# State-space sequence layer followed by a routed top-two mixture of experts

A Trainium2 kernel in raw Bass, and a series of changes to it. Each change is traced through the code, then its result is given.

The kernel runs a gated state-space layer over 128-token tiles and a top-two expert feed-forward over blocks of gathered rows, all in one program with a separate instruction stream per engine. `weave` calls each engine's `iteration` for t from 0 to NT, so that tile t, the output of earlier tiles and two or three expert blocks are interleaved. PE writes eight PSUM banks that are shared by role: bank[2] and bank[3] for keys, queries, scores and y, bank[4] and bank[5] for h1 and h3, bank[6] and bank[7] for turned blocks and expert outputs. ACT and DVE read those banks into SBUF, and Pool gathers, weighs and stores rows. Order between engines, and between dependent instructions of one engine other than PE's matmuls, comes from counted semaphores, with `again` leaving out a wait whose count is not above zero.

## The inputs

The reference program's inputs, by name, type and shape:

~~~text
L0_attn_u: float32 [4, 512, 128]
L0_attn_W_in: float32 [128, 812]
L0_attn_W_out: float32 [256, 128]
L0_attn_dt_bias: float32 [4]
L0_attn_B_bias: float32 [4, 128]
L0_attn_C_bias: float32 [4, 128]
L0_attn_B_norm_w: float32 [128]
L0_attn_C_norm_w: float32 [128]
L0_attn_D: float32 [4]
L0_ffn_Wr: float32 [128, 16]
L0_ffn_br: float32 [16]
L0_ffn_W1: float32 [16, 128, 512]
L0_ffn_W3: float32 [16, 128, 512]
L0_ffn_W2: float32 [16, 512, 128]
L0_ffn_gamma: float32 [16, 128]
L0_ffn_beta: float32 [16, 128]
~~~

## The kernel

This version passes the check below. Parts that the changes do not touch are left out, as marked.

~~~python
import concourse.bass as bass
from concourse import mybir
from contextlib import ExitStack
def build(nc, A_u, A_Win, A_Wout, A_dtb, A_Bb, A_Cb, A_Bw, A_Cw, A_D, A_Wr, A_br, A_W1, A_W3, A_W2,
          A_gamma, A_beta, A_out):
    fp32, bf16, fp16, i32 = mybir.dt.float32, mybir.dt.bfloat16, mybir.dt.float16, mybir.dt.int32
    ALU = mybir.AluOpType
    ACT = mybir.ActivationFunctionType
    X = mybir.AxisListType.X
    P = 128
    NBATCH, SEQ, DM = A_u.shape
    NT = NBATCH * SEQ // P
    TB = SEQ // P
    T = NT * P
    NH, DS = A_Bb.shape
    DI = A_Wout.shape[0]
    HD = DI // NH
    NA = (A_Win.shape[1] - 2 * DI - 2 * DS - 3 * NH)
    NE, _, F = A_W1.shape
    FC = F // P
    TOPK = 2
    NQ = TOPK * NT
    ZX, BC = 2 * DI, 2 * DS
    NARROW = 3 * NH + NA + NE
    WIDE = ZX + BC
    H = P // 2
    HALVES = (TOPK * T - NE) // H + NE
    NFULL = TOPK * T // P
    NMIX = NE // 2
    assert HALVES - 2 * NFULL <= 2 * NMIX
    NB = NFULL + NMIX
    NU = NFULL + 2 * NMIX
    DUMP = 1 + TOPK * T
    NRES = DUMP + NB * P
    SETS = 4
    HALF = 3
    SLOTS = 2 * HALF
    FIVE, MIXED = 5, 2
    assert T <= 2048 and NA == 32
    assert NB == FIVE * NMIX and 2 * NB == FIVE * NT
    PRE = 8480
    RESTS = 7
    WARM = 6
    WARM_ROUTING = 3
    ARMS = (4, 5, 7)
    THETA = (4, 5, 7, 3)
    ARMS_READ = (7, 8, 6, 0)
    CUT = (0, 1, 3, 2)
    Z_BANKS = (6, 7, 2, 3, 4, 5, 6, 7)
    EPS = 1e-5
    A_FLOOR = 1e-4
    SUMMED = 8
    ROWS = ((8, 10), (10, 12), (12, 14), (14, 16))
    MAGIC = 1.5 * 2.0 ** 23
    INV_2PI = 0.15915494309189535
    TWO_PI = 6.2831845
    HALF_PI = 1.5707963267948966
    TINY = 1e-37
    NEG = -1e30
    xn_dram = nc.dram_tensor("xn_dram", [T, DM], fp32, kind="Internal").ap()
    l_dram = nc.dram_tensor("l_dram", [NT, NH * P], fp32, kind="Internal").ap()
    e_dram = nc.dram_tensor("e_dram", [NT, NH * P], fp32, kind="Internal").ap()
    res_dram = nc.dram_tensor("res_dram", [NRES, DM], fp32, kind="Internal").ap()
    ctx = ExitStack()
    with ctx:
        def sb(name, shape, dt=fp32):
            return ctx.enter_context(nc.sbuf_tensor(name, shape, dt))
        def sem(name):
            return ctx.enter_context(nc.semaphore(name))
        def sems(name, n):
            return [sem(f"{name}{j}") for j in range(n)]
        bank = [ctx.enter_context(nc.psum_tensor(f"bank{i}", [P, 512], fp32)) for i in range(8)]
# ... lines 73 to 214 left out
        v_neg = scratch([P, NB])
        v_min = scratch([P, NB])
        v_emp = scratch([P, NB])
        v_row = scratch([P, NB])
        both_h = scratch([P, NT, NE], bf16)
        lane_h = (kqT[:, :, :].rearrange("p q c -> p (q c)").bitcast(fp16).rearrange("p (t l) -> p t l", l=P),
                  flat_rot.bitcast(fp16).rearrange("p (t l) -> p t l", l=P))
        row_h = blk[:, :, :].rearrange("p s d -> p (s d)")[:, 0:NQ * NB // 2].bitcast(fp16)\
            .rearrange("p (q b) -> p q b", b=NB)
        cut_ = [kq[:, q, :, :].rearrange("p h n -> p (h n)") for q in range(2)]
        assert used[0] <= PRE, used[0]
        x_in = sems("x_in", NBATCH)
        win_in, small_in, rest_in, xn_out, l_out = (sem(n) for n in (
            "win_in", "small_in", "rest_in", "xn_out", "l_out"))
        e_out = sem("e_out")
        l_in, e_in = sems("l_in", len(ROWS)), sems("e_in", 2)
        consts_set, later_set, pool_step, dve_step, act_step = (sem(n) for n in (
            "consts_set", "later_set", "pool_step", "dve_step", "act_step"))
        var_ready, rstd_ready, xnA_ready, xnV_ready, xnT_psum, xnT_ready, nar_psum, nar_ready = (sem(n) for n in (
            "var_ready", "rstd_ready", "xnA_ready", "xnV_ready", "xnT_psum", "xnT_ready", "nar_psum", "nar_ready"))
        spt_ready, spe_ready, spu_ready, spl_ready, spr_ready, bete_ready, bet1_ready = (sem(n) for n in (
            "spt_ready", "spe_ready", "spu_ready", "spl_ready", "spr_ready", "bete_ready", "bet1_ready"))
        adt_ready, L_psum, L_exp, L_copied, lrow_ready, erow_ready, bet_ready, betn_psum, omb_ready, turns_ready, theta_psum, theta_ready = (
            sem(n) for n in ("adt_ready", "L_psum", "L_exp", "L_copied", "lrow_ready", "erow_ready", "bet_ready", "betn_psum", "omb_ready",
                             "turns_ready", "theta_psum", "theta_ready"))
        top_in, top_out, both_ready, pos_psum, hot_ready, perm_psum, expert_ready, expert_psum, dtp_ready = (sem(n) for n in (
            "top_in", "top_out", "both_ready", "pos_psum", "hot_ready", "perm_psum", "expert_ready", "expert_psum",
            "dtp_ready"))
        pos_used, gidx_ready, sidx_ready, blk_e_ready = (sem(n) for n in (
            "pos_used", "gidx_ready", "sidx_ready", "blk_e_ready"))
        z_psum, z_ready, turns_cut, lg_read, tot_psum = (sem(n) for n in (
            "z_psum", "z_ready", "turns_cut", "lg_read", "tot_psum"))
        g_ready, lng_ready, wstate_ready, lnw_ready, rows_cut, arm_psum, decay_ready, own_ready, decay_done = (
            sem(n) for n in ("g_ready", "lng_ready", "wstate_ready", "lnw_ready", "rows_cut", "arm_psum", "decay_ready", "own_ready",
                             "decay_done"))
        names = ("x_psum bc_psum sq_done ms_ready rms_ready k0_ready q0_ready ang_ready"
                 " trig_ready xd_ready rot_dve rot_pool k_rot kT_psum qT_psum kT_ready qT_ready"
                 " score_psum sd_ready x_ready xs_ready gate_ready qs_ready inter_psum intra_psum state_psum bcw_ready"
                 " state_dec state_ready y_ready out_psum acc_done")
        s = {n: sem(n) for n in names.split()}
        fnames = ("blkT_psum blkT_ready h1_psum h3_psum gl_ready hm_ready y_psum"
                  " st_ready mv_ready ve_ready rstd_ready yc_ready res_ready turned_psum turned")
        f = {n: sem("f_" + n) for n in fnames.split()}
        blk_in, gam_in, res_out = sems("f_blk_in", SLOTS), sems("f_gam_in", SLOTS), sems("f_res_out", SLOTS)
        up_in, w2_in = sems("f_up_in", SETS), sems("f_w2_in", SETS)
        res_in = sems("res_in", 4)
        second_ready, fin_ready, fin_step, out_done = (sem(n) for n in (
            "second_ready", "fin_ready", "fin_step", "out_done"))
        PARTS = (0, 4, 9, 13, NT)
        BY_ACT = (0, 1)
        block = ctx.enter_context(nc.Block())
        def bc(ap, n, k):
            v = ap.unsqueeze(k + 1)
            shape = list(v.shape)
            shape[k + 1] = n
            return v.to_broadcast(shape)
        def nth(b, of):
            return b // of + 1
        def exists(b):
            return 0 <= b < NB
        def mixed(b):
            return 0 <= b < NB and b % FIVE == MIXED
        def mixes(b):
            return max(0, (b + FIVE - 1 - MIXED) // FIVE)
        def entry(b):
            return NFULL + mixes(b) if mixed(b) else b - mixes(b)
        def sets(b):
            u = b + mixes(b)
            return (u, u + 1) if mixed(b) else (u,)
        def user(u):
            return [b for b in range(NB) if u in sets(b)][0]
        def expert(u):
            b = user(u)
            return NFULL + 2 * mixes(b) + u - sets(b)[0] if mixed(b) else entry(b)
        def gammas(b):
            return sum(64 if mixed(c) else 32 for c in range(b % SLOTS, b + 1, SLOTS))
        def again(eng, sem_, v):
            if v > 0:
                eng.wait_ge(sem_, v)
        def blocks_of(t):
            b0 = FIVE * (t // 2) + 2 * (t % 2)
            return list(range(b0, b0 + 2 + t % 2))
        def weave(iteration):
            for t in range(NT + 1):
                iteration(t, t < NT, t > 0, (blocks_of(t) + [None])[0:3])
        def wait_xn(eng, t):
            b = t // TB
            if b in BY_ACT:
                eng.wait_ge(xnA_ready, BY_ACT.index(b) * TB + t % TB + 1)
            else:
                eng.wait_ge(xnV_ready, (b - len(BY_ACT)) * TB + t % TB + 1)
        @block.sync
        def _(sp_):
# ... lines 308 to 313 left out
            def spread(dst, src, done):
                sp_.dma_start(dst, src.rearrange("(o n) -> o n", o=1).to_broadcast([P, src.shape[0]]))\
                    .then_inc(done, 16)
# ... lines 317 to 326 left out
            for b in range(NBATCH):
                wait_xn(sp_, (b + 1) * TB - 1)
                sp_.dma_start(xn_v[:, b * TB:(b + 1) * TB, :], xrow[:, b * TB:(b + 1) * TB, :]).then_inc(xn_out, 16)
            def load(u):
                b, slot, old = user(u), u % SETS, u - SETS
# ... lines 332 to 355 left out
            def load_row(t):
                again(sp_, s["qs_ready"], t - 1)
                sp_.dma_start(e_row[:, t % 2, :], e_dram[t:t + 1, :].to_broadcast([P, NH * P])).then_inc(e_in[t % 2], 16)
# ... lines 359 to 386 left out
        def _(pool):
            g = nc.gpsimd
            n = [0]
            def link(ins):
                n[0] += 1
                ins.then_inc(pool_step, 1)
                pool.wait_ge(pool_step, n[0])
# ... lines 394 to 468 left out
            def cut_rows(t):
                q = [t0 <= t < t1 for t0, t1 in ROWS].index(True)
                pool.wait_ge(l_in[q], 16)
                rows = decay[:, t, :].rearrange("p (h i) -> p h i", i=P)
                g.affine_select(out=rows, in_=rows, compare_op=ALU.is_gt, fill=NEG,
                                base=0, pattern=[[0, NH], [1, P]], channel_multiplier=-1).then_inc(rows_cut, 1)
            def square_own(t):
                again(pool, decay_done, t)
                g.affine_select(out=own_sq[:, :, :], in_=bc(own[:, t, :], P, 1), compare_op=ALU.is_equal, fill=0.0,
                                base=0, pattern=[[0, NH], [1, P]], channel_multiplier=-1).then_inc(own_ready, 1)
            def gather(b):
                if not exists(b):
                    return
                again(pool, f["blkT_psum"], b - SLOTS + 1)
                g.indirect_dma_start(out=blk[:, b % SLOTS, :], out_offset=None, in_=xn_dram,
                                     in_offset=bass.IndirectOffsetOnAxis(ap=gidx[:, entry(b):entry(b) + 1], axis=0))\
                    .then_inc(blk_in[b % SLOTS], 16)
# ... lines 486 to 490 left out
            def rms_pow(t):
                pool.wait_ge(s["ms_ready"], t + 1)
                again(pool, s["q0_ready"], t)
                g.tensor_tensor(rms[:, :], ms[:, :], mhalf[:, 0:2], ALU.pow).then_inc(s["rms_ready"], 1)
            def rot_sine(t):
                pool.wait_ge(s["k0_ready"], t + 1)
                pool.wait_ge(s["q0_ready"], t + 1)
                pool.wait_ge(s["trig_ready"], t + 1)
                again(pool, s["k_rot"], 2 * t)
                sn = bc(trig[:, 0, :, :], 2, 0)
                x1, x2 = kq[:, :, :, 0:NA], kq[:, :, :, NA:2 * NA]
                g.tensor_tensor(rot[:, 1], x2, sn, ALU.mult).then_inc(s["rot_pool"], 1)
                g.tensor_tensor(rot[:, 3], x1, sn, ALU.mult).then_inc(s["rot_pool"], 1)
# ... lines 504 to 509 left out
            for b in range(4, SLOTS):
                gather(b)
            pool.wait_ge(sidx_ready, 1)
            def weigh_q(t):
                pool.wait_ge(s["qT_ready"], t + 1)
                pool.wait_ge(e_in[t % 2], 16 * (t // 2 + 1))
                again(pool, s["inter_psum"], t)
                g.tensor_tensor(qs[:, :], kqT[:, 1, :], e_row[:, t % 2, :], ALU.mult).then_inc(s["qs_ready"], 1)
            def finish(b):
                if not exists(b):
                    return
                pool.wait_ge(f["ve_ready"], b + 1)
                again(pool, f["res_ready"], b)
                g.tensor_tensor(rstd[:, :], mv[:, 1:2], mhalf[:, 0:1], ALU.pow).then_inc(f["rstd_ready"], 1)
            def store(b):
                if not exists(b):
                    return
                pool.wait_ge(f["res_ready"], b + 1)
                g.indirect_dma_start(out=res_dram, in_=res[:, b % HALF, :], in_offset=None,
                                     out_offset=bass.IndirectOffsetOnAxis(ap=sidx[:, entry(b):entry(b) + 1], axis=0))\
                    .then_inc(res_out[b % SLOTS], 16)
            def iteration(t, first, second, blocks):
                b0, b1, b2 = blocks
                if b0 is not None:
# ... lines 534 to 556 left out
        def _(pe):
# ... lines 558 to 595 left out
            W = NT * NH
            b4 = bet.rearrange("p (b j) h -> p b j h", j=TB)
            o4 = bank[3][:, 0:W].rearrange("p (b j h) -> p b j h", j=TB, h=NH)
            m(bank[3][:, 0:W], shift[:, :], bet.rearrange("p t h -> p (t h)"), start=True, stop=False)
            m(o4[:, :, 0:TB - 1, :], wrap[:, :], b4[:, :, 1:TB, :], start=False, stop=True).then_inc(betn_psum, 1)
            pe.wait_ge(adt_ready, 1)
            a_v = adt.rearrange("p t h -> p (t h)")
# ... lines 603 to 613 left out
            def sum_decays(t):
                out = bank[ARMS[t % 3]]
                again(pe, decay_ready, t - 2)
                for h in range(NH):
                    m(out[:, h * P:(h + 1) * P], adt[:, t, h:h + 1].to_broadcast([P, P]), tri,
                      start=(h == 0), stop=False)
                m(out[:, :], ident_h[:, :], neg_h[:, :, :].rearrange("p h i -> p (h i)"),
                  start=False, stop=True).then_inc(arm_psum, 1)
            def sum_turns(b):
                pe.wait_ge(turns_ready, b + 1)
                again(pe, decay_ready, ARMS_READ[b])
                if THETA[b] == 3:
                    pe.wait_ge(blk_e_ready, 1)
                v = turns[:, b * TB:(b + 1) * TB, :].rearrange("p j c -> p (j c)")
                m(bank[THETA[b]][:, :], tri, v, start=True, stop=False)
                for d in range(1, TB):
                    last = m(bank[THETA[b]][:, d * P:], ones, v[:, 0:(TB - d) * P], start=False, stop=(d == TB - 1))
                last.then_inc(theta_psum, 1)
            def invert(k):
                pe.wait_ge(hot_ready, k + 1)
                for t in range(NT):
                    q = k * NT + t
                    last = m(bank[6][:, 0:NB], lane_h[k][:, t, :], row_h[:, q, :], start=(q == 0), stop=(q == NQ - 1))
                if k == TOPK - 1:
                    last.then_inc(perm_psum, 1)
            def project_x(t):
                again(pe, s["x_ready"], t)
                again(pe, s["xs_ready"], t)
                again(pe, s["xd_ready"], t)
                m(bank[0][:, 0:DI], xnT[:, t * P:(t + 1) * P], w_in[:, DI:2 * DI], start=True, stop=True)\
                    .then_inc(s["x_psum"], 1)
            def project_bc(t):
                again(pe, s["state_ready"], t - 1)
                m(bank[1][:, 0:BC], xnT[:, t * P:(t + 1) * P], w_in[:, ZX:WIDE], start=True, stop=True)\
                    .then_inc(s["bc_psum"], 1)
# ... lines 649 to 656 left out
            pe.wait_ge(omb_ready, 1)
            nc.tensor.transpose(bank[3][0:1, 0:NU], full_n[0:NU], ident[0:NU, 0:NU]).then_inc(expert_psum, 1)
            sum_turns(1)
            sum_turns(2)
            invert(1)
            sum_turns(3)
            def turn_kq(t):
                pe.wait_ge(s["k_rot"], 2 * (t + 1))
                if t == 0:
                    pe.wait_ge(lrow_ready, 1)
                    pe.wait_ge(theta_ready, CUT.index(3) + 1)
                again(pe, s["sd_ready"], t)
                for h in range(NH):
                    last = nc.tensor.transpose(bank[2][:, h * P:(h + 1) * P], kq[:, 0, h, :], ident[:, :])
                last.then_inc(s["kT_psum"], 1)
                again(pe, s["y_ready"], t)
                for h in range(NH):
                    last = nc.tensor.transpose(bank[3][:, h * P:(h + 1) * P], kq[:, 1, h, :], ident[:, :])
                last.then_inc(s["qT_psum"], 1)
            def state_product(t):
                pe.wait_ge(s["xs_ready"], t + 1)
                again(pe, s["state_ready"], t)
                for h in range(NH):
                    last = m(bank[1][:, DI + h * HD:DI + (h + 1) * HD], kq[:, 0, h, :], xs_w[:, h, :],
                             start=True, stop=True)
                last.then_inc(s["state_psum"], 1)
            def scores(u):
                pe.wait_ge(s["kT_ready"], u + 1)
                pe.wait_ge(s["qT_ready"], u + 1)
                for h in range(NH):
                    last = m(bank[2][:, h * P:(h + 1) * P], kqT[:, 0, h * P:(h + 1) * P],
                             kqT[:, 1, h * P:(h + 1) * P], start=True, stop=True)
                last.then_inc(s["score_psum"], 1)
            def inter(u):
                again(pe, s["acc_done"], u)
                pe.wait_ge(s["xd_ready"], u + 1)
                for c in range(2):
                    m(bank[3][:, c * P:(c + 1) * P], x_d[:, u % 2, 2 * c:2 * c + 2, :].rearrange("p h d -> p (h d)"),
                      ident[:, :], is_transpose=True, start=(c == 0), stop=False)
                again(pe, s["state_ready"], u)
                pe.wait_ge(s["qs_ready"], u + 1)
                for h in range(NH):
                    lo, c = h % 2 * HD, h // 2 * P
                    last = m(bank[3][lo:lo + HD, c:c + P], state[:, h, :], qs[:, h * P:(h + 1) * P],
                             start=False, stop=False)
                last.then_inc(s["inter_psum"], 1)
            def intra(u):
                pe.wait_ge(s["sd_ready"], u + 1)
                pe.wait_ge(s["x_ready"], u + 1)
                for h in range(NH):
                    lo, c = h % 2 * HD, h // 2 * P
                    last = m(bank[3][lo:lo + HD, c:c + P], x_w[:, u % 2, h, :], sd[:, h, :], start=False,
                             stop=(h >= NH - 2))
                last.then_inc(s["intra_psum"], 1)
            def project_out(u):
                pe.wait_ge(s["y_ready"], u + 1)
                if u + 1 < NT:
                    pe.wait_ge(s["qT_ready"], u + 2)
                for c in range(2):
                    last = m(bank[3][:, 0:DM], yT[:, c * P:(c + 1) * P], w_out[:, c, :], start=(c == 0), stop=(c == 1))
                last.then_inc(s["out_psum"], 1)
            def turn_block(b):
                if exists(b):
                    pe.wait_ge(blk_in[b % SLOTS], 16 * nth(b, SLOTS))
                    again(pe, f["blkT_ready"], b)
                    again(pe, f["turned"], mixes(b - 2))
                    nc.tensor.transpose(bank[6][:, 0:P], blk[:, b % SLOTS, :], ident[:, :])\
                        .then_inc(f["blkT_psum"], 1)
            def up(b, n, out, done):
                if mixed(b):
                    for c in range(2):
                        lo, hi = c * F // 2, (c + 1) * F // 2
                        for k, u in enumerate(sets(b)):
                            last = m(bank[out][k * H:(k + 1) * H, lo:hi], blkT[:, b % 2, k * H:(k + 1) * H],
                                     w_up[:, u % SETS, n, lo:hi], start=True, stop=True)
                else:
                    u = sets(b)[0]
                    for c in range(FC):
                        last = m(bank[out][:, c * P:(c + 1) * P], w_up[:, u % SETS, n, c * P:(c + 1) * P],
                                 blkT[:, b % 2, :], start=True, stop=True)
                last.then_inc(f[done], 1)
            def rise(b):
                if exists(b):
                    pe.wait_ge(f["blkT_ready"], b + 1)
                    for u in sets(b):
                        pe.wait_ge(up_in[u % SETS], 32 * nth(u, SETS))
                    again(pe, f["gl_ready"], b)
                    up(b, 0, 4, "h1_psum")
                    again(pe, f["hm_ready"], b)
                    up(b, 1, 5, "h3_psum")
            def turn_h(b):
                if mixed(b):
                    pe.wait_ge(f["hm_ready"], b + 1)
                    pe.wait_ge(f["blkT_ready"], min(b + 3, NB))
                    for c in range(FC):
                        last = nc.tensor.transpose(bank[6][:, c * P:(c + 1) * P], hm[:, b % 2, c * P:(c + 1) * P],
                                                   ident[:, :])
                    last.then_inc(f["turned_psum"], 1)
            def down(b):
                if not exists(b):
                    return
                pe.wait_ge(f["hm_ready"], b + 1)
                for u in sets(b):
                    pe.wait_ge(w2_in[u % SETS], 16 * nth(u, SETS))
                again(pe, f["yc_ready"], b)
                if b == 0:
                    pe.wait_ge(theta_ready, NBATCH)
                if mixed(b):
                    pe.wait_ge(f["turned"], mixes(b) + 1)
                for c in range(FC):
                    if mixed(b):
                        for k, u in enumerate(sets(b)):
                            last = m(bank[7][k * H:(k + 1) * H, 0:DM], hT[:, c * P + k * H:c * P + (k + 1) * H],
                                     w2[:, u % SETS, c, :], start=(c == 0), stop=(c == FC - 1))
                    else:
                        u = sets(b)[0]
                        last = m(bank[7][:, 0:DM], hm[:, b % 2, c * P:(c + 1) * P], w2[:, u % SETS, c, :],
                                 start=(c == 0), stop=(c == FC - 1))
                last.then_inc(f["y_psum"], 1)
            def iteration(t, first, second, blocks):
                b0, b1, b2 = blocks
                begins, ends_ = t == 0, t == NT
                if begins:
                    pe.wait_ge(sidx_ready, 1)
                    turn_block(b0)
                    pe.wait_ge(theta_ready, 2)
                    rise(b0)
                    turn_block(b0 + 1)
                    turn_kq(t)
                    turn_block(b0 + 2)
                elif first:
                    project_x(t)
                if ends_:
                    down(b0 - 1)
                if t >= 2:
                    project_out(t - 2)
                if first and not begins:
                    project_bc(t)
                if b0 is not None and not begins:
                    rise(b0)
                    turn_h(b0 - 1)
                if second:
                    scores(t - 1)
                if b0 is not None and not ends_ and not begins:
                    down(b0 - 1)
                    turn_block(b0 + 2)
                if b1 is not None:
                    rise(b1)
                    turn_h(b1 - 1)
                if second:
                    inter(t - 1)
                    intra(t - 1)
                if b1 is not None:
                    down(b1 - 1)
                    turn_block(b1 + 2)
                if first and not begins:
                    turn_kq(t)
                if b2 is not None:
                    rise(b2)
                    down(b2 - 1)
                    turn_block(b2 + 2)
                if first:
                    state_product(t)
                if ends_:
# ... lines 821 to 823 left out
        def _(act):
            a = nc.scalar.activation
            nc.scalar.preload_act_table_set("natural_log_exp_and_others")
            for b in range(NBATCH):
# ... lines 828 to 833 left out
                if b:
                    act.wait_ge(xnT_psum, TB * b)
                    a(xnT[:, (b - 1) * SEQ:b * SEQ], bank[b - 1][:, :], ACT.Copy).then_inc(xnT_ready, 1)
            act.wait_ge(xnT_psum, TB * NBATCH)
            a(xnT[:, (NBATCH - 1) * SEQ:], bank[NBATCH - 1][:, :], ACT.Copy).then_inc(xnT_ready, 1)
            per = NT // 2
            for q in range(2):
                act.wait_ge(lg_read, q + 1)
                a(nar[:, q * per:(q + 1) * per, :].rearrange("p t c -> p (t c)"), bank[4 + q][:, 0:per * NARROW],
                  ACT.Copy).then_inc(nar_ready, 1)
            act.wait_ge(nar_ready, 2)
            a(bet_e, nar[:, :, 2 * NH:3 * NH], ACT.Exp, scale=-1.0).then_inc(bete_ready, 1)
# ... lines 846 to 853 left out
            for q in range(2 * NBATCH):
                act.wait_ge(z_psum, q + 1)
                b, c = q // 2, q % 2
                a(gate[:, c, b * SEQ:(b + 1) * SEQ], bank[Z_BANKS[q]][:, :], ACT.Copy).then_inc(z_ready, 1)
            act.wait_ge(top_in, 1)
            a(e2, m2, ACT.Exp).then_inc(top_out, 1)
# ... lines 860 to 862 left out
            act.wait_ge(L_psum, 1)
            a(eL[:, :, :, :].rearrange("p a t h -> p (a t h)"), bank[2][:, 0:3 * NT * NH], ACT.Exp)\
                .then_inc(L_exp, 1)
            a(L_s.rearrange("p t h -> p (t h)"), bank[2][:, 0:NT * NH], ACT.Copy).then_inc(L_copied, 1)
            a(lrow[0:NT * NH, :], bank[2][0:NT * NH, 3 * NT * NH:3 * NT * NH + P], ACT.Copy).then_inc(lrow_ready, 1)
            act.wait_ge(g_ready, 1)
            a(lnG, gmax, ACT.Ln).then_inc(lng_ready, 1)
            act.wait_ge(lrow_ready, 1)
            a(erow[0:NT * NH, :], lrow[0:NT * NH, :], ACT.Exp).then_inc(erow_ready, 1)
            first_trig = trig[:, 0, :, :].rearrange("p h n -> p (h n)")
            def squares(t):
                act.wait_ge(s["bc_psum"], t + 1)
                again(act, s["k_rot"], 2 * t)
                for n in range(2):
                    a((ang[:, :], first_trig)[n] if t == 0 else flat_rot[:, n * DS:(n + 1) * DS], bank[1][:, n * DS:(n + 1) * DS], ACT.Square,
                      accum_out=ms[:, n:n + 1]).then_inc(s["sq_done"], 1)
            act.wait_ge(lnw_ready, 1)
            for t in range(NT):
                if t == SUMMED + 4:
                    squares(0)
                if t >= SUMMED:
                    act.wait_ge(rows_cut, t + 1 - SUMMED)
                else:
                    act.wait_ge(arm_psum, t + 1)
                for h in range(NH):
                    d_h = decay[:, t, h * P:(h + 1) * P]
                    last = a(d_h, d_h if t >= SUMMED else bank[ARMS[t % 3]][:, h * P:(h + 1) * P], ACT.Exp,
                             bias=lnw[:, t, h:h + 1])
                last.then_inc(decay_ready, 1)
            def sines(t):
                act.wait_ge(theta_ready, (1, 2, NBATCH, NBATCH)[t // TB])
                act.wait_ge(s["sq_done"], 2 * (t + 1) if t == 0 else 2 * t)
                a(ang[:, :], theta[:, t, :], ACT.Abs).then_inc(s["ang_ready"], 1)
                again(act, s["k_rot"], 2 * t)
                again(act, s["rot_pool"], 2 * t)
                a(trig[:, 0, :, :].rearrange("p h n -> p (h n)"), theta[:, t, :], ACT.Sin, scale=TWO_PI)
                act.wait_ge(s["ang_ready"], t + 1)
                a(trig[:, 1, :, :].rearrange("p h n -> p (h n)"), ang[:, :], ACT.Sin, scale=-TWO_PI,
                  bias=half_pi[:, 0:1]).then_inc(s["trig_ready"], 1)
            def out_kq(t):
                act.wait_ge(s["kT_psum"], t + 1)
                a(kqT[:, 0, :], bank[2][:, :], ACT.Copy).then_inc(s["kT_ready"], 1)
                act.wait_ge(s["qT_psum"], t + 1)
                a(kqT[:, 1, :], bank[3][:, :], ACT.Copy).then_inc(s["qT_ready"], 1)
            def weigh(t):
                act.wait_ge(s["x_psum"], t + 1)
                if t == 0:
                    act.wait_ge(wstate_ready, 1)
                again(act, s["state_psum"], t)
                for h in range(NH):
                    last = a(xs_w[:, h, :], bank[0][:, h * HD:(h + 1) * HD], ACT.Copy,
                             scale=wstate[:, t, h:h + 1])
                last.then_inc(s["xs_ready"], 1)
            def gates(t):
                tile = gate[:, :, t * P:(t + 1) * P]
                a(tile, tile, ACT.Silu).then_inc(s["gate_ready"], 1)
                again(act, s["inter_psum"], t - 1)
                for h in range(NH):
                    last = a(x_d[:, t % 2, h, :], bank[0][:, h * HD:(h + 1) * HD], ACT.Copy, scale=dskip[:, h:h + 1])
                last.then_inc(s["xd_ready"], 1)
                again(act, s["intra_psum"], t - 1)
                a(x_w[:, t % 2, :, :].rearrange("p h d -> p (h d)"), bank[0][:, 0:DI], ACT.Copy)\
                    .then_inc(s["x_ready"], 1)
            def out_block(b):
                if exists(b):
                    act.wait_ge(f["blkT_psum"], b + 1)
                    again(act, f["h3_psum"], b - 1)
                    a(blkT[:, b % 2, :], bank[6][:, 0:P], ACT.Copy).then_inc(f["blkT_ready"], 1)
            def silu(b):
                if exists(b):
                    act.wait_ge(f["h1_psum"], b + 1)
                    again(act, f["hm_ready"], b)
                    a(gl, bank[4][:, :], ACT.Silu).then_inc(f["gl_ready"], 1)
            def out_h(b):
                if mixed(b):
                    act.wait_ge(f["turned_psum"], mixes(b) + 1)
                    again(act, f["y_psum"], b - FIVE + 1)
                    a(hT[:, :], bank[6][:, :], ACT.Copy).then_inc(f["turned"], 1)
            def iteration(t, first, second, blocks):
                b0, b1, b2 = blocks
                begins = t == 0
# ... lines 944 to 972 left out
            def weigh_results(q):
                act.wait_ge(res_in[q], 16 * TOPK)
                for t in range(PARTS[q], PARTS[q + 1]):
                    second = decay[:, :, :].rearrange("p t c -> p (t c)")[:, T + t * DM:T + (t + 1) * DM]
                    last = a(second, second, ACT.Copy, scale=wtop[:, 1, t:t + 1])
                last.then_inc(second_ready, 1)
# ... lines 979 to 981 left out
        def _(dve):
# ... lines 983 to 985 left out
            def link(ins):
                n[0] += 1
                ins.then_inc(dve_step, 1)
                dve.wait_ge(dve_step, n[0])
            v.memset(state[:, :, :], 0.0)
            v.memset(zer, 0.0)
            def of(b):
                return slice(b * TB, (b + 1) * TB)
# ... lines 994 to 1023 left out
            def pick_top(src, mx, onehot):
                link(tt(rt, src, bc(mx, NE, 1), ALU.is_equal))
                link(stt(sc1, rt, -float(NE), bc(iota_e[:, :], NT, 0), ALU.mult, ALU.add))
                link(v.tensor_reduce(posb[:, 0, :], sc1, X, ALU.min))
                link(tt(onehot, sc1, bc(posb[:, 0, :], NE, 1), ALU.is_equal))
# ... lines 1029 to 1070 left out
            def one_hots(k):
                q0, q1 = k * NT, (k + 1) * NT
                link(tt(row_h[:, q0:q1, :], bc(iota_k, NT, 0), bc(blk_h[:, k, :], NB, 1), ALU.is_equal))
                if k == TOPK - 1:
                    dve.wait_ge(expert_psum, 1)
                    v.tensor_copy(blk_e[:, :], bank[3][0:1, 0:NU]).then_inc(blk_e_ready, 1)
                tt(row_h[:, q0:q1, :], row_h[:, q0:q1, :], bc(val_h[:, q0:q1], NB, 1), ALU.mult)
                tt(lane_h[k], bc(iota_l, NT, 0), bc(lan_h[:, k, :], P, 1), ALU.is_equal).then_inc(hot_ready, 1)
# ... lines 1079 to 1094 left out
            link(tt(v_row, won, v_min, ALU.max))
            ts(gidx[:, :], v_row, 1.0, -1.0, ALU.max, ALU.add).then_inc(gidx_ready, 1)
            ts(v_neg, won, 0.0, float(T), ALU.is_lt, ALU.mult)
            link(stt(v_emp, won, 0.0, dump, ALU.is_equal, ALU.mult))
            link(tt(v_row, v_row, v_emp, ALU.add))
            tt(sidx[:, :], v_row, v_neg, ALU.add).then_inc(sidx_ready, 1)
            def cut_turns(b):
                sums, done = bank[THETA[b]], CUT.index(b)
                dve.wait_ge(theta_psum, b + 1)
                cut = turns[:, b * TB:(b + 1) * TB, :].rearrange("p j c -> p (j c)") if b >= 2 else cut_[b]
                ts(cut, sums[:, :], MAGIC, -MAGIC, ALU.add, ALU.add).then_inc(turns_cut, 1)
                dve.wait_ge(turns_cut, done + 1)
                tt(theta[:, b * TB:(b + 1) * TB, :].rearrange("p j c -> p (j c)"), sums[:, :], cut,
                   ALU.subtract).then_inc(theta_ready, 1)
            def diagonal(t):
                dve.wait_ge(decay_ready, t + 1)
                dve.wait_ge(own_ready, t + 1)
                tt(decay[:, t, :], decay[:, t, :], own_sq[:, :, :].rearrange("p h i -> p (h i)"), ALU.add)\
                    .then_inc(decay_done, 1)
            def mean_square(t):
                dve.wait_ge(s["sq_done"], 2 * (t + 1))
                again(dve, s["rms_ready"], t)
                ts(ms[:, :], ms[:, :], 1.0 / DS, EPS, ALU.mult, ALU.add).then_inc(s["ms_ready"], 1)
            def norm_kq(t):
                dve.wait_ge(s["bcw_ready"], t + 1)
                dve.wait_ge(s["rms_ready"], t + 1)
                again(dve, s["state_psum"], t)
                if t == 0:
                    dve.wait_ge(theta_ready, 2)
                for q, done in enumerate(("k0_ready", "q0_ready")):
                    stt(kq[:, q], bc(bn_kq[:, q, :], NH, 0), rms[:, q:q + 1], bias_kq[:, q], ALU.mult, ALU.add)\
                        .then_inc(s[done], 1)
            def weigh_bc(t):
                dve.wait_ge(s["sq_done"], 2 * (t + 1))
                again(dve, s["intra_psum"], t - 1)
                tt(bn_kq, bank[1][:, 0:BC].rearrange("p (q n) -> p q n", n=DS), nw_kq[:, :, :], ALU.mult)\
                    .then_inc(s["bcw_ready"], 1)
            def rot_cosine(t):
                dve.wait_ge(s["k0_ready"], t + 1)
                dve.wait_ge(s["q0_ready"], t + 1)
                dve.wait_ge(s["trig_ready"], t + 1)
                cs = bc(trig[:, 1, :, :], 2, 0)
                x1, x2 = kq[:, :, :, 0:NA], kq[:, :, :, NA:2 * NA]
                tt(rot[:, 0], x1, cs, ALU.mult).then_inc(s["rot_dve"], 1)
                tt(rot[:, 2], x2, cs, ALU.mult).then_inc(s["rot_dve"], 1)
            def rotate(t):
                dve.wait_ge(s["rot_dve"], 2 * (t + 1))
                dve.wait_ge(s["rot_pool"], 2 * (t + 1))
                x1, x2 = kq[:, :, :, 0:NA], kq[:, :, :, NA:2 * NA]
                tt(x1, rot[:, 0], rot[:, 1], ALU.subtract).then_inc(s["k_rot"], 1)
                tt(x2, rot[:, 2], rot[:, 3], ALU.add).then_inc(s["k_rot"], 1)
            def mask(u):
                dve.wait_ge(decay_done, u + 1)
                dve.wait_ge(s["score_psum"], u + 1)
                if u + 1 < NT:
                    dve.wait_ge(s["k0_ready"], u + 2)
                    dve.wait_ge(s["q0_ready"], u + 2)
                tt(sd[:, :, :].rearrange("p h i -> p (h i)"), bank[2][:, :], decay[:, u, :], ALU.mult)\
                    .then_inc(s["sd_ready"], 1)
            def fade(u):
                dve.wait_ge(s["inter_psum"], u + 1)
                if u == 0:
                    dve.wait_ge(wstate_ready, 1)
                tt(state[:, :, :], state[:, :, :], bc(eL[:, 2, u, :], HD, 1), ALU.mult).then_inc(s["state_dec"], 1)
            def carry(u):
                dve.wait_ge(s["state_psum"], u + 1)
                dve.wait_ge(s["state_dec"], u + 1)
                tt(state[:, :, :], state[:, :, :], bank[1][:, DI:2 * DI].rearrange("p (h d) -> p h d", d=HD), ALU.add)\
                    .then_inc(s["state_ready"], 1)
            def gate_y(u):
                dve.wait_ge(s["intra_psum"], u + 1)
                dve.wait_ge(s["gate_ready"], u + 1)
                again(dve, s["out_psum"], u)
                tt(yT[:, :].rearrange("p (c i) -> p c i", i=P), bank[3][:, 0:DI].rearrange("p (c i) -> p c i", i=P),
                   gate[:, :, u * P:(u + 1) * P], ALU.mult).then_inc(s["y_ready"], 1)
            def add_out(u):
                dve.wait_ge(s["out_psum"], u + 1)
                tt(acc[:, u, :], acc[:, u, :], bank[3][:, 0:DM], ALU.add).then_inc(s["acc_done"], 1)
            def product(b):
                if not exists(b):
                    return
                dve.wait_ge(f["h3_psum"], b + 1)
                dve.wait_ge(f["gl_ready"], b + 1)
                again(dve, f["y_psum"], b - 1)
                tt(hm[:, b % 2, :], gl, bank[5][:, :], ALU.mult).then_inc(f["hm_ready"], 1)
# ... lines 1180 to 1203 left out
            def iteration(t, first, second, blocks):
# ... lines 1205 to 1218 left out
                if b0 is not None:
                    norm_y(b0 - 2)
                if not first:
                    shift_block(b0 - 2)
                    norm_y(b1 - 2)
                if t >= 2:
                    add_out(t - 2)
                if first and not begins:
                    mean_square(t)
                    weigh_bc(t)
                    norm_kq(t)
                if b0 is not None:
                    if first:
                        shift_block(b0 - 2)
                    product(b0)
                if not first:
                    shift_block(b1 - 2)
                if second:
                    mask(t - 1)
                if b1 is not None and first:
                    norm_y(b1 - 2)
                if begins:
                    diagonal(0)
                elif first:
                    rot_cosine(t)
                if first and not begins:
                    rotate(t)
                if second and first:
                    fade(t - 1)
                    carry(t - 1)
                if second:
                    gate_y(t - 1)
                if b1 is not None and first:
                    shift_block(b1 - 2)
                    product(b1)
                if b2 is not None:
                    norm_y(b2 - 2)
                if t + 1 < NT:
# ... lines 1257 to 1277 left out
_INS = ['L0_attn_u', 'L0_attn_W_in', 'L0_attn_W_out', 'L0_attn_dt_bias', 'L0_attn_B_bias', 'L0_attn_C_bias',
        'L0_attn_B_norm_w', 'L0_attn_C_norm_w', 'L0_attn_D', 'L0_ffn_Wr', 'L0_ffn_br', 'L0_ffn_W1', 'L0_ffn_W3',
        'L0_ffn_W2', 'L0_ffn_gamma', 'L0_ffn_beta']
def kernel(**inputs):
# ... lines 1282 to 1287 left out
    for name in _INS:
        a = _np.ascontiguousarray(inputs[name])
        arrays[f"in_{name}_dram"] = a
        args.append(nc.dram_tensor(f"in_{name}_dram", a.shape, _mybir.dt.from_np(a.dtype), kind="ExternalInput").ap())
    u = inputs['L0_attn_u']
    out = nc.dram_tensor("out_0_dram", tuple(u.shape), _mybir.dt.float32, kind="ExternalOutput").ap()
# ... lines 1294 to 1297 left out
~~~

## The check

Each version is built for the chip and then run in the instruction-level simulator with its race detector on. The run must end, and the outputs must be finite and agree with the reference within bounds. A version can fail by a data race (a PSUM bank conflict among them), a semaphore race, a deadlock, NaN or inf, wrong values, a read of memory that it has not written, or a refusal by the build. The simulator fills memory that was never written with NaN and refuses most reads of bytes that still belong to an earlier tile.

## Change 1, to the kernel above

This one passes the check and is taken as given; a later change starts from it.

~~~diff
--- before.py
+++ after.py
@@ -262,6 +262,8 @@
             "second_ready", "fin_ready", "fin_step", "out_done"))
         PARTS = (0, 4, 9, 13, NT)
         BY_ACT = (0, 1)
+        def q_bank(t):
+            return bank[4] if t > 0 and t % 2 == 0 else bank[3]
         block = ctx.enter_context(nc.Block())
         def bc(ap, n, k):
             v = ap.unsqueeze(k + 1)
@@ -669,9 +671,12 @@
                 for h in range(NH):
                     last = nc.tensor.transpose(bank[2][:, h * P:(h + 1) * P], kq[:, 0, h, :], ident[:, :])
                 last.then_inc(s["kT_psum"], 1)
-                again(pe, s["y_ready"], t)
+                if t > 0 and t % 2 == 0:
+                    pe.wait_ge(f["gl_ready"], blocks_of(t)[1] + 1)
+                else:
+                    again(pe, s["y_ready"], t)
                 for h in range(NH):
-                    last = nc.tensor.transpose(bank[3][:, h * P:(h + 1) * P], kq[:, 1, h, :], ident[:, :])
+                    last = nc.tensor.transpose(q_bank(t)[:, h * P:(h + 1) * P], kq[:, 1, h, :], ident[:, :])
                 last.then_inc(s["qT_psum"], 1)
             def state_product(t):
                 pe.wait_ge(s["xs_ready"], t + 1)
@@ -710,7 +715,7 @@
                 last.then_inc(s["intra_psum"], 1)
             def project_out(u):
                 pe.wait_ge(s["y_ready"], u + 1)
-                if u + 1 < NT:
+                if u % 2 == 0:
                     pe.wait_ge(s["qT_ready"], u + 2)
                 for c in range(2):
                     last = m(bank[3][:, 0:DM], yT[:, c * P:(c + 1) * P], w_out[:, c, :], start=(c == 0), stop=(c == 1))
@@ -741,6 +746,8 @@
                     for u in sets(b):
                         pe.wait_ge(up_in[u % SETS], 32 * nth(u, SETS))
                     again(pe, f["gl_ready"], b)
+                    if mixed(b):
+                        again(pe, s["qT_ready"], 2 * mixes(b) + 1)
                     up(b, 0, 4, "h1_psum")
                     again(pe, f["hm_ready"], b)
                     up(b, 1, 5, "h3_psum")
@@ -903,7 +910,7 @@
                 act.wait_ge(s["kT_psum"], t + 1)
                 a(kqT[:, 0, :], bank[2][:, :], ACT.Copy).then_inc(s["kT_ready"], 1)
                 act.wait_ge(s["qT_psum"], t + 1)
-                a(kqT[:, 1, :], bank[3][:, :], ACT.Copy).then_inc(s["qT_ready"], 1)
+                a(kqT[:, 1, :], q_bank(t)[:, :], ACT.Copy).then_inc(s["qT_ready"], 1)
             def weigh(t):
                 act.wait_ge(s["x_psum"], t + 1)
                 if t == 0:
~~~

## Change 2, to the kernel above

This one passes the check and is taken as given; some later changes start from it.

~~~diff
--- before.py
+++ after.py
@@ -800,11 +800,12 @@
                 if b0 is not None and not ends_ and not begins:
                     down(b0 - 1)
                     turn_block(b0 + 2)
+                if second:
+                    inter(t - 1)
                 if b1 is not None:
                     rise(b1)
                     turn_h(b1 - 1)
                 if second:
-                    inter(t - 1)
                     intra(t - 1)
                 if b1 is not None:
                     down(b1 - 1)
@@ -891,7 +892,6 @@
                 last.then_inc(decay_ready, 1)
             def sines(t):
                 act.wait_ge(theta_ready, (1, 2, NBATCH, NBATCH)[t // TB])
-                act.wait_ge(s["sq_done"], 2 * (t + 1) if t == 0 else 2 * t)
                 a(ang[:, :], theta[:, t, :], ACT.Abs).then_inc(s["ang_ready"], 1)
                 again(act, s["k_rot"], 2 * t)
                 again(act, s["rot_pool"], 2 * t)
@@ -1241,10 +1241,11 @@
                     diagonal(0)
                 elif first:
                     rot_cosine(t)
+                if second and first:
+                    fade(t - 1)
                 if first and not begins:
                     rotate(t)
                 if second and first:
-                    fade(t - 1)
                     carry(t - 1)
                 if second:
                     gate_y(t - 1)
~~~

## Change 3, on top of change 2

~~~diff
--- before.py
+++ after.py
@@ -221,7 +221,7 @@
                   flat_rot.bitcast(fp16).rearrange("p (t l) -> p t l", l=P))
         row_h = blk[:, :, :].rearrange("p s d -> p (s d)")[:, 0:NQ * NB // 2].bitcast(fp16)\
             .rearrange("p (q b) -> p q b", b=NB)
-        cut_ = [kq[:, q, :, :].rearrange("p h n -> p (h n)") for q in range(2)]
+        cut_ = kq[:, :, :, :].rearrange("p q h n -> p (q h n)")[:, 0:TB * NH * NA]
         assert used[0] <= PRE, used[0]
         x_in = sems("x_in", NBATCH)
         win_in, small_in, rest_in, xn_out, l_out = (sem(n) for n in (
@@ -777,7 +777,6 @@
                 b0, b1, b2 = blocks
                 begins, ends_ = t == 0, t == NT
                 if begins:
-                    pe.wait_ge(sidx_ready, 1)
                     turn_block(b0)
                     pe.wait_ge(theta_ready, 2)
                     rise(b0)
@@ -892,6 +891,7 @@
                 last.then_inc(decay_ready, 1)
             def sines(t):
                 act.wait_ge(theta_ready, (1, 2, NBATCH, NBATCH)[t // TB])
+                act.wait_ge(s["sq_done"], 2 * (t + 1) if t == 0 else 2 * t)
                 a(ang[:, :], theta[:, t, :], ACT.Abs).then_inc(s["ang_ready"], 1)
                 again(act, s["k_rot"], 2 * t)
                 again(act, s["rot_pool"], 2 * t)
@@ -1101,7 +1101,7 @@
             def cut_turns(b):
                 sums, done = bank[THETA[b]], CUT.index(b)
                 dve.wait_ge(theta_psum, b + 1)
-                cut = turns[:, b * TB:(b + 1) * TB, :].rearrange("p j c -> p (j c)") if b >= 2 else cut_[b]
+                cut = turns[:, 0:TB, :].rearrange("p j c -> p (j c)") if b >= 2 else cut_
                 ts(cut, sums[:, :], MAGIC, -MAGIC, ALU.add, ALU.add).then_inc(turns_cut, 1)
                 dve.wait_ge(turns_cut, done + 1)
                 tt(theta[:, b * TB:(b + 1) * TB, :].rearrange("p j c -> p (j c)"), sums[:, :], cut,
~~~

The change shares one cut_ scratch and one turns slice among the cut_turns calls, drops PE's sidx_ready wait, and restores the sq_done wait in sines. Two things are to be checked: whether DVE has finished with the invert result in bank[6] before turn_block(0) overwrites it, and whether each subtract has read its shared scratch before the next cut_turns rewrites it.

After the `gidx_ready` increment DVE still issues `ts(v_neg, won, ...)` and `link(stt(v_emp, won, ...))` on `won`, whose definition is left out and which is taken as the invert result in bank[6], and `sidx_ready` follows them. With PE's wait gone, `turn_block(0)` waits only for `blk_in[0]` of 16, which a gather indexed by `gidx` can supply. Nothing printed covers those two reads, so bank[6] holds one fault. It is met later, because `turn_block(0)` needs a whole indirect DMA, with about 2 µs of fixed cost by the Trainium skill's DMA page, while `cut_turns(1)` needs `theta_psum` of 2 from a `sum_turns(1)` already ahead on PE.

`cut_turns(0)` writes `cut_` with `ts`, waits for `turns_cut` of 1, and reads `cut_` in the subtract that raises `theta_ready`. `cut_turns(1)` waits only for `theta_psum` of 2 and then writes the same 512 columns of `kq`. `turns_cut` of 1 covers the first `ts`, not the subtract, and no printed DVE wait for `theta_ready` stands between them. In this kernel order between dependent instructions of one engine other than PE's matmuls comes from counted semaphores, so queue order does not serve. The write races with the earlier subtract's read.

Verdict: it fails with a data race.

Result: the version failed with a data race.

~~~text
RaceCondition: Single-core race (core 0)
WRITE(kq) without proper synchronization with prior op READ(kq) which is DVE instruction #120, but this WRITE is only synchronized with DVE instructions through #119.
Prior Instruction I-5274 : DVE TensorTensor wait:S[turns_cut]>=1 out=[dt.float32@theta_set:[[2048, 128], [1, 512]]] in=[dt.float32@bank4_set:[[512, 128], [1, 512]], dt.float32@kq_set:[[1024, 128], [1, 512]]] op=AluOpType.subtract  update:S[theta_ready]++1
[cut]
~~~

## Change 4, on top of change 2

~~~diff
--- before.py
+++ after.py
@@ -892,6 +892,7 @@
                 last.then_inc(decay_ready, 1)
             def sines(t):
                 act.wait_ge(theta_ready, (1, 2, NBATCH, NBATCH)[t // TB])
+                act.wait_ge(s["sq_done"], 2 * (t + 1) if t == 0 else 2 * t)
                 a(ang[:, :], theta[:, t, :], ACT.Abs).then_inc(s["ang_ready"], 1)
                 again(act, s["k_rot"], 2 * t)
                 again(act, s["rot_pool"], 2 * t)
~~~

The change puts back the sq_done wait in sines, for a count of 2 at t = 0 and 2 * t afterwards. Two things are to be checked: whether ACT always issues the squares calls that supply this count ahead of sines(t), and whether the wait at t = 0 covers both Square writes, to ang and to trig, before Abs and Sin overwrite them.

`sines` is defined after the decay loop, and that loop calls `squares(0)` at `t == SUMMED + 4`, so both Squares are in ACT's queue ahead of any `sines`. For t of 1 and more the count is 2t, the Squares of tiles 0 to t - 1. The version it starts from already waits in `sines(t)` for `k_rot` of 2t. That needs `rotate(t - 1)`, hence `rot_cosine(t - 1)`, `norm_kq(t - 1)` and `weigh_bc(t - 1)`, and the last waits for `sq_done` of 2t. Those Squares therefore stand ahead of `sines(t)` on ACT already, and the added wait asks for nothing that lies behind it.

At t = 0 the expression `2 * (t + 1) if t == 0 else 2 * t` gives 2. Each Square of `squares(0)` increments `sq_done` once on completion, n = 0 with output `ang` and n = 1 with output `first_trig`, which is `trig[:, 0, :, :]`. A count of 2 therefore covers both writes. Abs into `ang` and the first Sin into `trig[:, 0]` both stand after the wait in ACT's queue. The second Sin writes `trig[:, 1]`, which no Square touches.

Verdict: it passes the check.

Result: the version passed the check.

## Change 5, on top of change 2

~~~diff
--- before.py
+++ after.py
@@ -221,7 +221,7 @@
                   flat_rot.bitcast(fp16).rearrange("p (t l) -> p t l", l=P))
         row_h = blk[:, :, :].rearrange("p s d -> p (s d)")[:, 0:NQ * NB // 2].bitcast(fp16)\
             .rearrange("p (q b) -> p q b", b=NB)
-        cut_ = [kq[:, q, :, :].rearrange("p h n -> p (h n)") for q in range(2)]
+        cut_ = kq[:, :, :, :].rearrange("p q h n -> p (q h n)")[:, 0:TB * NH * NA]
         assert used[0] <= PRE, used[0]
         x_in = sems("x_in", NBATCH)
         win_in, small_in, rest_in, xn_out, l_out = (sem(n) for n in (
@@ -777,7 +777,6 @@
                 b0, b1, b2 = blocks
                 begins, ends_ = t == 0, t == NT
                 if begins:
-                    pe.wait_ge(sidx_ready, 1)
                     turn_block(b0)
                     pe.wait_ge(theta_ready, 2)
                     rise(b0)
@@ -870,12 +869,11 @@
             a(lnG, gmax, ACT.Ln).then_inc(lng_ready, 1)
             act.wait_ge(lrow_ready, 1)
             a(erow[0:NT * NH, :], lrow[0:NT * NH, :], ACT.Exp).then_inc(erow_ready, 1)
-            first_trig = trig[:, 0, :, :].rearrange("p h n -> p (h n)")
             def squares(t):
                 act.wait_ge(s["bc_psum"], t + 1)
                 again(act, s["k_rot"], 2 * t)
                 for n in range(2):
-                    a((ang[:, :], first_trig)[n] if t == 0 else flat_rot[:, n * DS:(n + 1) * DS], bank[1][:, n * DS:(n + 1) * DS], ACT.Square,
+                    a(ang[:, :] if t == 0 else flat_rot[:, n * DS:(n + 1) * DS], bank[1][:, n * DS:(n + 1) * DS], ACT.Square,
                       accum_out=ms[:, n:n + 1]).then_inc(s["sq_done"], 1)
             act.wait_ge(lnw_ready, 1)
             for t in range(NT):
@@ -1101,7 +1099,7 @@
             def cut_turns(b):
                 sums, done = bank[THETA[b]], CUT.index(b)
                 dve.wait_ge(theta_psum, b + 1)
-                cut = turns[:, b * TB:(b + 1) * TB, :].rearrange("p j c -> p (j c)") if b >= 2 else cut_[b]
+                cut = turns[:, 0:TB, :].rearrange("p j c -> p (j c)") if b >= 2 else cut_
                 ts(cut, sums[:, :], MAGIC, -MAGIC, ALU.add, ALU.add).then_inc(turns_cut, 1)
                 dve.wait_ge(turns_cut, done + 1)
                 tt(theta[:, b * TB:(b + 1) * TB, :].rearrange("p j c -> p (j c)"), sums[:, :], cut,
@@ -1119,8 +1117,6 @@
                 dve.wait_ge(s["bcw_ready"], t + 1)
                 dve.wait_ge(s["rms_ready"], t + 1)
                 again(dve, s["state_psum"], t)
-                if t == 0:
-                    dve.wait_ge(theta_ready, 2)
                 for q, done in enumerate(("k0_ready", "q0_ready")):
                     stt(kq[:, q], bc(bn_kq[:, q, :], NH, 0), rms[:, q:q + 1], bias_kq[:, q], ALU.mult, ALU.add)\
                         .then_inc(s[done], 1)
~~~

The change shares scratch among the cut_turns calls, sends both Square outputs of squares(0) to ang, and drops PE's sidx_ready wait and norm_kq's theta_ready wait. Two things are to be checked: whether DVE has finished with the invert result in bank[6] before turn_block(0) overwrites it, and whether the two Square writes and the Abs write to ang are ordered as the race detector requires.

`turn_block(0)` now waits only for `blk_in[0]` of 16. DVE's uses of `won`, taken as the invert result, in `ts(v_neg, ...)` and `stt(v_emp, ...)` come after `gidx_ready`, and of PE's waits ahead of `turn_block(0)` only the dropped one for `sidx_ready` covered them, so bank[6] is exposed.

In `squares(0)` both Squares now write `ang[:, :]`. Each posts `sq_done`, but no wait stands between n = 0 and n = 1, so the second write is unordered with the first. The Abs of `sines(0)` has no `sq_done` wait of its own either. Nobody uses the Square values in `ang`, and the sums go to separate columns of `ms`, so between the two Squares only the checker's rule is broken.

Two more risks sit on `kq`. `cut_turns(1)` rewrites `cut_` without waiting for the subtract of `cut_turns(0)`, and `norm_kq(0)` writes `kq` without `theta_ready` of 2. The Squares come first: the second directly follows the first on ACT inside the decay loop. `cut_turns` stands behind the chain that ends in `sidx_ready`, `norm_kq(0)` needs `bcw_ready` and thus `sq_done` of 2, and `turn_block(0)` needs a gathered block.

Verdict: it fails with a data race.

Result: the version failed with a data race.

~~~text
RaceCondition: Single-core race (core 0)
WRITE(ang) without proper synchronization with prior op WRITE(ang) which is Activation instruction #83, but this WRITE is only synchronized with Activation instructions through #62.
Prior Instruction I-4308 : ACT Activation wait:S[bc_psum]>=1 out=[dt.float32@ang_set:[[128, 128], [1, 128]], dt.float32@ms_set:[[2, 128], [1, 1]]] in=[dt.float32@bank1_set:[[512, 128], [1, 128]], 0, 1, 0] func=ActivationFunctionType.Square  update:S[sq_done]++1
Current Instruction I-4309 : ACT Activation out=[dt.float32@ang_set:[[128, 128], [1, 128]], dt.float32@ms_set+1:[[2, 128], [1, 1]]] in=[dt.float32@bank1_set+128:[[512, 128], [1, 128]], 0, 1, 0] func=ActivationFunctionType.Square  update:S[sq_done]++1
~~~

## Change 6, on top of change 1

~~~diff
--- before.py
+++ after.py
@@ -263,7 +263,7 @@
         PARTS = (0, 4, 9, 13, NT)
         BY_ACT = (0, 1)
         def q_bank(t):
-            return bank[4] if t > 0 and t % 2 == 0 else bank[3]
+            return bank[4] if t % 2 == 0 else bank[3]
         block = ctx.enter_context(nc.Block())
         def bc(ap, n, k):
             v = ap.unsqueeze(k + 1)
@@ -747,7 +747,7 @@
                         pe.wait_ge(up_in[u % SETS], 32 * nth(u, SETS))
                     again(pe, f["gl_ready"], b)
                     if mixed(b):
-                        again(pe, s["qT_ready"], 2 * mixes(b) + 1)
+                        pe.wait_ge(s["qT_ready"], 2 * mixes(b) + 1)
                     up(b, 0, 4, "h1_psum")
                     again(pe, f["hm_ready"], b)
                     up(b, 1, 5, "h3_psum")
~~~

The change puts qT of t = 0 in bank[4] too, leaving turn_kq's waits as they were, and writes rise's again on qT_ready as a plain wait. Two things are to be checked: whether silu(0) has read h1 from bank[4] before turn_kq(0) writes qT there, and whether out_kq(0) has read that qT before rise(1) writes bank[4].

At t = 0, PE issues `rise(0)`, `turn_block(b0 + 1)` and then `turn_kq(0)`. `rise(0)` leaves h1 of block 0 in bank[4], and `silu(0)` on ACT reads the bank and raises `gl_ready` to 1. `turn_kq(0)` now writes qT there too. Its condition is still `if t > 0 and t % 2 == 0`, so t = 0 takes the else branch, `again(pe, s["y_ready"], t)`, which waits for nothing when the count is 0. Its other waits are `k_rot` of 2, `lrow_ready`, and `theta_ready` of 3; `again` on `sd_ready` of 0 is empty. `turn_block(1)` asks for `blkT_ready` of 1, the copy made before h1 existed. No wait on `gl_ready` stands between the h1 matmuls and the qT transposes, and `k_rot` leads back on ACT to `trig_ready` of `sines(0)`, whose place ahead of `silu(0)` is in the lines left out, so PE writes the bank unordered with ACT's read of it.

The second place holds a further fault. `rise(1)` writes bank[4] after waiting for `gl_ready` of 1, but its `qT_ready` wait applies only under `if mixed(b)`, and 1 % 5 is not 2. The read in `out_kq(0)` is not covered. The first fault is met earlier, since `turn_kq(0)` precedes `rise(1)` on PE.

Verdict: it fails with a data race.

Result: the version failed with a data race.

~~~text
PsumBankConflict: PSUM bank conflict (core 0): PE WRITE(bank4) and the earlier Activation READ(bank4) both use PSUM bank 4, partitions 0-31, and nothing orders them: the earlier instruction is Activation instruction #115 and engine PE is only synchronized with Activation instructions through #114. Two engines may not access one 2048-byte PSUM bank within the same 32-partition quadrant at the same time, reads included and whether or not their bytes overlap (here partitions 0-127 on Activation and 0-127 on PE): the bank is one single-ported RAM per partition and the hardware does not arbitrate. On trn2 the NEFF runs to completion and NRT reports TRAINIUM_NC_ERROR_TYPE_PSUM_COLLISION (NRT_EXEC_COMPLETED_WITH_ERR, code 1004), a colliding read can return corrupted data and a colliding Activation or DVE write is mostly dropped; measured for every pairing of a PE write, an Activation read or write and a DVE read or write in one block, clean across quadrants and across banks. Order the two with a semaphore wait, or put them on different banks. (neuron-cc's scheduler fences such pairs, in a pass concourse does not run; Tile serializes the accesses to each PSUM bank.)
[cut]
~~~
